# A change to a kernel

A Trainium2 kernel in raw Bass. Each change is traced through the code before it is run; then its result is given, and at the end why.

## The inputs

From the reference program:

~~~python
kernel_name = 'mk_hybrid_d2_jaxref_r8_e9aa1a'
~~~

The reference program's inputs, by name, type and shape:

~~~text
L0_attn_a_x: float32 [8, 512, 128]
L0_attn_a_Wq: float32 [128, 128]
L0_attn_a_bq: float32 [128]
L0_attn_a_Wk: float32 [128, 128]
L0_attn_a_bk: float32 [128]
L0_attn_a_Wv: float32 [128, 128]
L0_attn_a_bv: float32 [128]
L0_attn_a_Wo: float32 [128, 128]
L0_attn_a_bo: float32 [128]
L0_attn_b_W_qkv: float32 [128, 384]
L0_attn_b_u_qkv: float32 [384]
L0_attn_b_sigma_qkv: float32 [1]
L0_attn_b_W_proj: float32 [128, 128]
L0_attn_b_u_proj: float32 [128]
L0_attn_b_sigma_proj: float32 [1]
L0_ffn_Wr: float32 [128, 8]
L0_ffn_W1: float32 [8, 128, 512]
L0_ffn_W2: float32 [8, 512, 128]
L1_attn_a_norm1_w: float32 [128]
L1_attn_a_norm2_w: float32 [128]
L1_attn_a_g_wq: float32 [128, 128]
L1_attn_a_g_kv_down: float32 [128, 32]
L1_attn_a_g_k_up: float32 [32, 32]
L1_attn_a_g_v_up: float32 [32, 32]
L1_attn_a_g_wo: float32 [128, 128]
L1_attn_a_l_wq: float32 [128, 128]
L1_attn_a_l_wk: float32 [128, 32]
L1_attn_a_l_wv: float32 [128, 32]
L1_attn_a_l_wo: float32 [128, 128]
L1_attn_b_Wu: float32 [256, 128]
L1_attn_b_bu: float32 [256]
L1_attn_b_Wv: float32 [256, 128]
L1_attn_b_bv: float32 [256]
L1_attn_b_Wo: float32 [128, 256]
L1_attn_b_bo: float32 [128]
L1_attn_b_zero: float32 [8, 1]
L1_attn_b_pos: float32 [8, 255]
L1_ffn_qweights: int32 [6, 128, 128]
L1_ffn_scales: float32 [6, 128, 8]
L1_ffn_biases: float32 [6, 128]
L1_ffn_lora_a: float32 [6, 32, 128]
L1_ffn_lora_b: float32 [6, 128, 32]
L1_ffn_ln_gamma: float32 [3, 128]
L1_ffn_ln_beta: float32 [3, 128]
~~~

## The kernel

This version passes the check below. Parts that the changes do not touch are left out, as marked.

~~~python
from contextlib import ExitStack
import numpy as np
import concourse.bass as bass
from concourse import mybir
F32 = mybir.dt.float32
BF16 = mybir.dt.bfloat16
FP16 = mybir.dt.float16
I32 = mybir.dt.int32
U32 = mybir.dt.uint32
ALU = mybir.AluOpType
ACT = mybir.ActivationFunctionType
AX = mybir.AxisListType
P = 128
B, S = 8, 512
T = S // P
NT = B * T
H, HD = 16, 8
G = 4
KVH = 4
E, F = 8, 512
# ... lines 21 to 23 left out
FEAT = 2
class Signal:
    def __init__(self, sem, per, lead):
        self.sem, self.per, self.lead = sem, per, lead
    def at(self, n, c=None):
        c = self.per if c is None else c
        return n * self.per + (self.lead * self.per + c)
# ... lines 31 to 39 left out
    def at(self, n, p, c=None):
        c = self.per if c is None else c
        return n * (self.per // 2) + (self.lead * self.per + c - p * (self.per // 2))
# ... lines 43 to 50 left out
    def sb(self, name, shape, dt):
        return self.ctx.enter_context(self.nc.sbuf_tensor(f"{self.name}_{name}", shape, dt))
    def counter(self, name, per=1, lead=0):
        self.sems.append(self.ctx.enter_context(self.nc.semaphore(f"{self.name}_{name}")))
        s = Signal(self.sems[-1], per, lead)
        if lead:
            self.credits.append(s)
        return s
# ... lines 59 to 61 left out
        for sem in s.sems if lead else []:
# ... lines 63 to 65 left out
        for sem in self.sems:
# ... lines 67 to 86 left out
class Steps:
# ... lines 88 to 94 left out
    def end(self):
        assert self.c == self.counted.per, (self.counted.per, self.c)
class Norm:
    PER = {"layer": 2, "rms": 4, "layer_rms": 4}
    def __init__(self, st, res, eps, kind, second=None, second_steps=0, keep=None, out=None):
# ... lines 100 to 107 left out
        self.out = st.sb("normed", [P, 2, T, P], F32) if keep is None and out is None else out
# ... lines 109 to 113 left out
        self.normed = st.counter("normed", 1, 2)
        self.normed2 = st.counter("normed2", 1, 2) if kind == "layer_rms" else self.normed
# ... lines 116 to 155 left out
    def apply(self, dve, n, p, free, free_at):
        dve.wait_ge(self.pool_steps.sem, self.pool_steps.at(n))
        dve.wait_ge(free.sem, free_at)
        dve.wait_ge(self.normed2.sem, self.normed2.at(n - 2))
        if self.also_read is not None:
            dve.wait_ge(self.also_read.sem, self.also_read.at(n - 2))
        for j in range(T):
            x = self.res[:, bass.ds(n * T + j, 1), :].rearrange("p a b -> p (a b)")
            out = self.first_out(n, p, j)
            if self.kind == "rms":
                ins = dve.tensor_scalar(out, x, self.rstd[:, p, j:j + 1], None, ALU.mult)
            else:
                ins = dve.tensor_scalar(out, x, self.mv[:, p, j, 0:1], self.rstd[:, p, j:j + 1],
                                        ALU.subtract, ALU.mult)
        ins.then_inc(self.normed.sem, 1)
    def apply_second(self, act, n, p, free, free_at):
        act.wait_ge(self.normed.sem, self.normed.at(n))
        act.wait_ge(free.sem, free_at)
        for j in range(T):
            ins = act.activation(self.out2[:, p, j, :], self.first_out(n, p, j), ACT.Copy, scale=self.factor[:, p, j:j + 1])
        ins.then_inc(self.normed2.sem, 1)
class Feed:
    def __init__(self, st, k, norm, turned_bank):
        self.norm, self.k, self.bank = norm, k, turned_bank
        self.xT = st.sb("xT", [P, 2, S], F32)
        self.turned = st.counter("turned", 1, 2)
        self.xT_ready = st.counter("xT_ready", 1, 1)
    def vector(self, dve, n, p):
        self.norm.apply(dve, n, p, self.turned, self.turned.at(n - 2))
        self.norm.stats(dve, n + 1, 1 - p)
    def tensor(self, pe, n, p):
# ... lines 187 to 191 left out
        ins.then_inc(self.turned.sem, 1)
    def scalar(self, act, n, p, users, users_at):
        if self.norm.out2 is not None:
            self.norm.apply_second(act, n, p, self.turned, self.turned.at(n - 2))
        act.wait_ge(self.turned.sem, self.turned.at(n))
        act.wait_ge(users.sem, users_at)
        act.activation(self.xT[:, p, :], self.bank, ACT.Copy).then_inc(self.xT_ready.sem, 1)
def linear_attention(nc, k):
    with Stage(nc, "lin") as st:
        norm = Norm(st, k.x, 1e-5, "layer")
        bank = [k.ps[:, i, :] for i in range(8)]
        feed = Feed(st, k, norm, bank[0])
        ps_q, ps_kv, ps_sum, ps_out = bank[1], k.ps[:, 2:4, :], bank[4], bank[7]
        QUOT = P + H
        numden = k.ps[:, 5:7, 0:2 * QUOT].rearrange("p b (j f) -> p b j f", j=2)
        kv_view = ps_kv.rearrange("p b (j f) -> p (b j) f", j=2)
# ... lines 208 to 218 left out
        aT = st.sb("aT", [P, 2, S], F32)
# ... lines 220 to 249 left out
        def _(act):
            def front(n, p):
                feed.scalar(act, n, p, kv_ready, kv_ready.at(n - 2))
                act.wait_ge(q_ready.sem, q_ready.at(n))
                act.wait_ge(phi.sem, phi.at(n - 1))
                act.activation(eq[:, :], ps_q, ACT.Exp, bias=k.bq).then_inc(eq_ready.sem, 1)
                act.wait_ge(kv_ready.sem, kv_ready.at(n))
                act.activation(ek[:, :, :], kv_view[:, :, 0:P], ACT.Exp).then_inc(ek_ready.sem, 1)
                act.wait_ge(sums_ready.sem, sums_ready.at(n - 2))
                act.activation(vone[:, p, :, 0:P], kv_view[:, :, P:2 * P], ACT.Copy).then_inc(v_ready.sem, 1)
            def copy_quotients(n, p):
                act.wait_ge(q_turned.sem, q_turned.at(n))
                act.wait_ge(out_ready.sem, out_ready.at(n - 2))
                act.activation(aT[:, p, :], ps_sum, ACT.Copy).then_inc(aT_ready.sem, 1)
            walk(act, front, copy_quotients)
        @block.tensor
        def _(pe):
            def project(n, p):
                pe.wait_ge(feed.xT_ready.sem, feed.xT_ready.at(n))
# ... lines 269 to 277 stand in the diff
                pe.wait_ge(v_ready.sem, v_ready.at(n))
                pe.wait_ge(aT_ready.sem, aT_ready.at(n - 1))
                for j in range(T):
                    ins = pe.matmul(ps_sum[:, 0:QUOT], phik[:, p, j, :], vone[:, p, j, :], start=(j == 0), stop=(j == T - 1))
                ins.then_inc(sums_ready.sem, 1)
# ... lines 283 to 285 left out
                for j in range(T):
                    ins = pe.matmul(numden[:, j // 2, j % 2, :], phiq[:, p, j * P:(j + 1) * P], kvbd[:, p, :], start=True, stop=True)
                ins.then_inc(numden_ready.sem, 1)
            def output(n, p):
                pe.wait_ge(back_v.sem, back_v.at(n, 3))
# ... lines 291 to 301 stand in the diff
                    feed.tensor(pe, n, p)
                if n_back is not None:
                    sums(n_back, p_back)
                if n is not None:
# ... lines 306 to 312 left out
        def _(dve):
# ... lines 314 to 319 left out
            def phi_k(n, p, steps):
                dve.wait_ge(ek_ready.sem, ek_ready.at(n))
                dve.wait_ge(v_ready.sem, v_ready.at(n))
                steps.did(dve.tensor_scalar(rk[:, :, :], kv_view[:, :, 0:P], 0.0, None, ALU.max))
# ... lines 324 to 332 left out
            def divide(n, p):
# ... lines 334 to 340 left out
                for b in range(2):
                    ins = dve.tensor_tensor(quot[:, 2 * b:2 * b + 2, :].rearrange("p j (h d) -> p j h d", d=HD),
                                            numden[:, b, :, 0:P].rearrange("p j (h d) -> p j h d", d=HD),
                                            rden[:, b, :, :].unsqueeze(3).to_broadcast([P, 2, H, HD]), ALU.mult)
                steps.did(ins)
            def add(n):
                dve.wait_ge(out_ready.sem, out_ready.at(n))
                x = k.x[:, tiles(n), :].rearrange("p a b -> p (a b)")
                dve.tensor_tensor(x, ps_out, x, ALU.add).then_inc(back_v.sem, 1)
            def body(n, p, first=False):
                feed.vector(dve, n, p)
                steps = Steps(dve, phi, n)
                if not first:
# ... lines 354 to 359 left out
            feed.vector(dve, 0, 0)
# ... lines 361 to 387 left out
def experts(nc, k, io, name):
    earlier, k.expert_layers = k.expert_layers, k.expert_layers + 1
    with Stage(nc, name) as st:
# ... lines 391 to 393 left out
        feed = Feed(st, k, norm, bank[0])
        ps_gate = bank[1][:, 0:T * E].rearrange("p (j e) -> p j e", j=T)
        ps_rank = bank[2][:, 0:(T + 1) * E].rearrange("p (j e) -> p j e", e=E)
        ps_turn, ps_hid, ps_out = bank[3:5], bank[5:7], (bank[7], bank[1])
# ... lines 398 to 409 left out
        place = st.sb("place", [P, T, E], F32)
# ... lines 411 to 450 left out
        turned, rT_ready = st.counter("rows_turned"), st.counter("rT_ready", 1, 2)
# ... lines 452 to 505 left out
        def _(pool):
# ... lines 507 to 512 left out
            def scatter(n, p, last=None):
# ... lines 514 to 519 left out
                for j in range(T):
                    if last is not None and j == T - 3:
                        gone(*last)
# ... lines 523 to 525 left out
            def gone(n, p):
# ... lines 527 to 537 left out
            gone(B - 1, 1)
# ... lines 539 to 550 left out
        def _(act):
            def front(n, p):
                feed.scalar(act, n, p, logits_ready, logits_ready.at(n - 2))
            def soft(n, p):
                act.wait_ge(gap_ready.sem, gap_ready.at(n))
                act.activation(e2[:, :], gap[:, :], ACT.Exp).then_inc(e2_ready.sem, 1)
                act.wait_ge(norm.normed.sem, norm.normed.at(n))
# ... lines 558 to 568 left out
        def _(pe):
            def front(n, p):
                feed.tensor(pe, n, p)
                pe.wait_ge(feed.xT_ready.sem, feed.xT_ready.at(n))
                pe.wait_ge(routed.sem, routed.at(n - 1, 1))
                for j in range(T):
                    ins = pe.matmul(ps_gate[:, j, :], feed.xT[:, p, j * P:(j + 1) * P], k.Wr, start=True, stop=True)
                ins.then_inc(logits_ready.sem, 1)
            def rank(n, p):
                pe.wait_ge(routed.sem, routed.at(n, TAKEN))
                pe.matmul(ps_rank, k.before, taken[:, :, :], start=True, stop=True)
                for d in range(1, T + 1):
                    ins = pe.matmul(ps_rank[:, d:T + 1, :], k.onesb, taken[:, 0:T + 1 - d, :], start=False, stop=True,
                                    skip_group_check=True)
# ... lines 583 to 587 left out
            def turn(g, u):
# ... lines 589 to 591 left out
                pe.transpose(ps_turn[u % 2][:, 0:P], rows_in[:, u % RING, 0:P], k.ident).then_inc(turned.sem, 1)
# ... lines 593 to 600 left out
            def project(g, u):
# ... lines 602 to 604 left out
                for c in range(C):
                    ins = pe.matmul(ps_out[u % 2][:, 0:P], hid[:, u % 2, c * P:(c + 1) * P],
# ... lines 607 to 611 left out
        def _(dve):
            def front(n, p):
                feed.vector(dve, n, p)
            def route(n, p):
# ... lines 616 to 626 left out
                dve.tensor_tensor(gap[:, :], best[:, :, 1], best[:, :, 0], ALU.subtract).then_inc(gap_ready.sem, 1)
# ... lines 628 to 630 left out
                iota = k.iota.unsqueeze(1).unsqueeze(1).to_broadcast([P, 2, T, E])
                steps.did(dve.tensor_tensor(hot[:, :, :, :], iota, indexf[:, :, :].unsqueeze(3).to_broadcast([P, 2, T, E]), ALU.is_equal))
# ... lines 633 to 642 left out
                steps.did(dve.tensor_tensor(place[:, :, :], ps_rank[:, 0:T, :],
                                            placed[:, p, :].unsqueeze(1).to_broadcast([P, T, E]), ALU.add))
# ... lines 645 to 685 left out
            def copy_rows(g, u):
                dve.wait_ge(turned.sem, turned.at(step(g, u)))
# ... lines 688 to 726 left out
    return sum(plan(i).chunks for i in range(m))
def grouped_attention(nc, k, io):
    HEADS = H + KVH
    scale = float(np.float32(HD) ** np.float32(-0.5))
    def need(eng, signal, value):
        if value > 0:
            eng.wait_ge(signal.sem, value)
    with Stage(nc, "grp") as st:
# ... lines 735 to 742 left out
        xT = st.sb("xT", [P, S], F32)
# ... lines 744 to 750 left out
        unit = st.sb("unit", [P, T, HEADS * HD], F32)
# ... lines 752 to 760 left out
        aT = st.sb("aT", [P, S], F32)
# ... lines 762 to 770 left out
        normed = st.counter("normed")
# ... lines 772 to 926 left out
        def _(act):
            def copy_xT(m):
                act.wait_ge(x_turned.sem, x_turned.at(m))
                need(act, qkv_ready, qkv_ready.at(m - 1))
                act.activation(xT[:, :], misc[0], ACT.Copy).then_inc(xT_ready.sem, 1)
# ... lines 932 to 935 left out
            def copy_aT(m):
                act.wait_ge(q_turned.sem, q_turned.at(m))
                need(act, out_ready, out_ready.at(m - 1))
                act.activation(aT[:, :], misc[0], ACT.Copy).then_inc(aT_ready.sem, 1)
            def exponent(m, c):
# ... lines 941 to 947 left out
                act.activation(at.pair(pt[:, s % 2, :], pair, seg)[:, :, 0:w], ring[(chunks_before(m) + c) % 2][:, :, 0:w],
                               ACT.Exp, scale=scale).then_inc(exp_done.sem, 1)
# ... lines 950 to 963 left out
        def _(pe):
            def turn_x(m):
                if m < B:
                    pe.wait_ge(normed.sem, normed.at(m))
# ... lines 968 to 1103 left out
        def _(dve):
# ... lines 1105 to 1119 left out
            def apply(m):
                p = m % 2
                dve.wait_ge(powered.sem, powered.at(m, 2))
                src, to = of(k.x, m), of(h, m)
                for j in range(T):
                    ins = dve.tensor_scalar(to[:, j, :], src[:, j, :], mv[:, p, j, 0:1], rstd[:, p, j:j + 1], ALU.subtract, ALU.mult)
                ins.then_inc(normed.sem, 1)
            def copy_xT(m):
                dve.wait_ge(x_turned.sem, x_turned.at(m))
                need(dve, qkv_ready, qkv_ready.at(m - 1))
                dve.tensor_copy(xT[:, :], misc[0]).then_inc(xT_ready.sem, 1)
# ... lines 1131 to 1139 left out
            def even_half(m):
# ... lines 1141 to 1149 left out
                dve.tensor_tensor(re, prod[0][:, :, :, :], prod[1][:, :, :, :], ALU.subtract).then_inc(even.sem, 1)
# ... lines 1151 to 1170 left out
            def units(m):
# ... lines 1172 to 1174 left out
                dve.tensor_tensor(unit[:, :, :].rearrange("p t (h e) -> p (t h) e", e=HD),
                                  rot[:, :, :].rearrange("p t (h e) -> p (t h) e", e=HD),
                                  w0[:, :].unsqueeze(2).to_broadcast([P, T * HEADS, HD]), ALU.mult).then_inc(unit_ready.sem, 1)
            def low_parts(m):
                dve.wait_ge(high.sem, high.at(m))
                dve.tensor_tensor(parts_of(0, 1), whole(0), parts_of(0, 0), ALU.subtract)
                dve.tensor_tensor(parts_of(1, 1), whole(1), parts_of(1, 0), ALU.subtract).then_inc(low.sem, 1)
# ... lines 1182 to 1205 left out
            def copy_aT(m):
                dve.wait_ge(q_turned.sem, q_turned.at(m))
                need(dve, out_ready, out_ready.at(m - 1))
                dve.tensor_copy(aT[:, :], misc[0]).then_inc(aT_ready.sem, 1)
# ... lines 1210 to 1281 left out
def soft_attention(nc, k):
# ... lines 1283 to 1288 left out
    scale = float(np.float32(HD) ** np.float32(-0.5))
# ... lines 1290 to 1292 left out
    def need(eng, signal, value):
        if value > 0:
            eng.wait_ge(signal.sem, value)
    with Stage(nc, "soft") as st:
# ... lines 1297 to 1301 left out
        entry = st.sb("entry", [P, 2, T, P], F32)
        xT = st.sb("xT", [P, 2, S], F32)
# ... lines 1304 to 1316 left out
        aT = st.sb("aT", [P, S], F32)
# ... lines 1318 to 1324 left out
        normed = st.counter("normed")
# ... lines 1326 to 1394 left out
        def _(sp):
            def load(m):
# ... lines 1397 to 1402 left out
                for first, last, done in (0, 4, loaded[i][0]), (4, PAIRS2, loaded[i][1]):
                    for row, count in ((0, 1), (1, 2), (3, 3)):
                        for at, b in ((0, 0), (64, 1)):
                            sp.dma_start(qst[at + HD * row:at + HD * (row + count), i, first:last, :], to_q[m, b, 0:HD * count, first:last, :]).then_inc(done.sem, 16)
                    for at, b in ((0, 0), (64, 1)):
                        sp.dma_start(kst[at:at + 48, i, first:last, :], to_k[m, b, :, first:last, :]).then_inc(done.sem, 16)
                        sp.dma_start(qst[at + 48:at + 51, i, first:last, :], k.zeros[:, first:last, :]).then_inc(done.sem, 16)
# ... lines 1410 to 1415 left out
        def _(pool):
# ... lines 1417 to 1423 left out
            def low_part(m, which):
                pool.wait_ge(middle.sem, middle.at(m, which + 1))
                pool.tensor_tensor(parts[:, m % 2, which, 2, :], rest[:, which, :], parts[:, m % 2, which, 1, :], ALU.subtract).then_inc(low.sem, 1)
# ... lines 1427 to 1458 left out
        def _(act):
            def copy_xT(m):
                act.wait_ge(x_turned.sem, x_turned.at(m))
                need(act, v_ready, v_ready.at(m - 2))
                act.activation(xT[:, m % 2, :], bank[HALF_B if m == 1 else HALF_A], ACT.Copy).then_inc(xT_ready.sem, 1)
# ... lines 1464 to 1489 left out
            def fill(i):
                zeros, ones = k.zero_row.bitcast(BF16)[:, 0:PAIRS2 * S], k.one_row.bitcast(BF16)[:, 0:PAIRS2 * S]
                for b in range(2):
                    act.dma_start(qst[64 * b + 51:64 * b + 64, i, :, :].rearrange("p r t -> p (r t)"), zeros.to_broadcast([13, PAIRS2 * S])).then_inc(stacks_set[i].sem, 16)
                    act.dma_start(kst[64 * b + 48:64 * b + 64, i, :, :].rearrange("p r t -> p (r t)"), ones.to_broadcast([16, PAIRS2 * S])).then_inc(stacks_set[i].sem, 16)
            def exponent(n, c):
# ... lines 1496 to 1500 left out
                act.activation(LATENT.pair(pt[:, s % 2, :], pair, seg)[:, :, 0:w], ring[second_turn(n, c) % RING3][:, :, 0:w],
                               ACT.Exp, scale=scale).then_inc(exp_done.sem, 1)
# ... lines 1503 to 1506 left out
            def copy_aT(n):
                act.wait_ge(q_turned.sem, q_turned.at(n))
                need(act, out_ready, out_ready.at(n - 1))
                act.activation(aT[:, :], sums[1], ACT.Copy).then_inc(aT_ready.sem, 1)
# ... lines 1511 to 1559 left out
        def _(pe):
            def turn_x(m):
                pe.wait_ge(normed.sem, normed.at(m))
# ... lines 1563 to 1569 left out
                for j in range(T):
                    ins = pe.transpose(o[:, j * P:(j + 1) * P], entry[:, m % 2, j, :], k.ident)
                ins.then_inc(x_turned.sem, 1)
            def project(m, which):
# ... lines 1574 to 1579 left out
                pe.matmul(project_bank(m, which), k.Wqkv_s[:, which * P:(which + 1) * P], xT[:, m % 2, :],
                          start=True, stop=True).then_inc(qk_ready.sem, 1)
            def project_v(m):
# ... lines 1583 to 1587 left out
                for j in range(T):
                    ins = pe.matmul(o[:, j * P:(j + 1) * P], xT[:, m % 2, j * P:(j + 1) * P], k.Wqkv_s[:, 2 * P:3 * P], start=True, stop=True)
                ins.then_inc(v_ready.sem, 1)
            def first_scores(n, d):
# ... lines 1592 to 1600 left out
                for x, (tile, at, keys) in enumerate(QUERY_TILES[seg]):
                    for b in range(2):
                        pe.matmul(o[:, b, at:at + keys], qst[64 * b:64 * b + 64, i, rs, tile * P:(tile + 1) * P],
                                  kst[64 * b:64 * b + 64, i, rs, 0:keys], start=(x == 0), stop=True, skip_group_check=True)
                at, w = MASKED[seg]
                mask = k.causal_q if w == P else k.causal_q.unsqueeze(1).to_broadcast([P, 2, P])
                for b in range(2):
                    ins = pe.matmul(o[:, b, at:at + w], k.identb, mask, start=False, stop=True, skip_group_check=True)
# ... lines 1609 to 1626 left out
            def exponents(n, c):
# ... lines 1628 to 1634 left out
                for x, (j, col, w) in enumerate(LATENT.segs[seg]):
                    for b in range(2):
                        ins = pe.matmul(ring[t % RING3][:, b, col:col + w], kst[64 * b:64 * b + 64, i, rs, j * P:(j + 1) * P],
                                        qst[64 * b:64 * b + 64, i, rs, j * P:j * P + w], start=(x == 0), stop=True, skip_group_check=True)
                ins.then_inc(weighed.sem, 1)
            def values(n, s, i):
                half, par = s // 2, s % 2
                for x, (j, q, seg, a, w, ready) in enumerate(LATENT.pieces[i]):
# ... lines 1643 to 1651 left out
                    for g in range(G):
                        ins = pe.matmul(sums[half][32 * g:32 * g + 32, q:q + w], vpad[:, n % 2, par, j, 4 * half + g, :],
                                        LATENT.head(pt[:, s % 2, :], g, seg, a, w), start=(par == i == x == 0), stop=True, skip_group_check=True)
# ... lines 1655 to 1677 left out
            def output(n):
# ... lines 1679 to 1681 left out
                for j in range(T):
                    ins = pe.matmul(sums[0][:, j * P:(j + 1) * P], aT[:, j * P:(j + 1) * P], k.Wproj_s[:, :], start=True, stop=True)
# ... lines 1684 to 1727 left out
        def _(dve):
            def stats(m):
# ... lines 1730 to 1735 left out
                need(dve, normed, normed.at(m - 2))
# ... lines 1737 to 1739 left out
            def apply(m):
                dve.wait_ge(powered.sem, powered.at(m))
                need(dve, x_turned, x_turned.at(m - 2))
                for j in range(T):
                    ins = dve.tensor_scalar(entry[:, m % 2, j, :], k.x[:, m * T + j, :], mv[:, m % 2, j, 0:1], rstd[:, m % 2, j:j + 1],
                                            ALU.subtract, ALU.mult)
                ins.then_inc(normed.sem, 1)
            def rest_part(m, which):
                dve.wait_ge(high.sem, high.at(m, which + 1))
                need(dve, low, low.at(m - 1, which + 1))
                dve.tensor_tensor(rest[:, which, :], project_bank(m, which), parts[:, m % 2, which, 0, :], ALU.subtract).then_inc(rest_ready.sem, 1)
# ... lines 1751 to 1759 left out
            def split_maxima(n, half):
# ... lines 1761 to 1766 left out
                dve.scalar_tensor_tensor(mrest[:, :, :, :], mx[:, :, half, :, :], -1.0, to[0], ALU.mult, ALU.subtract).then_inc(m_split.sem, 1)
# ... lines 1768 to 1770 left out
                dve.tensor_tensor(to[2], mrest[:, :, :, :], to[1], ALU.subtract).then_inc(m_split.sem, 1)
            def divide(n, half):
# ... lines 1773 to 1778 left out
                dve.tensor_tensor(quotient[:, :, 64 * half:64 * half + 64].rearrange("p t (s d) -> p t s d", d=HD),
                                  both[:, :, :, 0:HD], rden[:, :, :].unsqueeze(3).to_broadcast([P, T, 8, HD]), ALU.mult).then_inc(divided.sem, 1)
# ... lines 1781 to 1786 left out
            apply(0)
            apply(1)
# ... lines 1789 to 1793 left out
            apply(2)
# ... lines 1795 to 1799 left out
            for n in range(B):
                for c in range(PASS):
# ... lines 1802 to 1805 left out
                    if n + 3 < B and c == 2:
                        apply(n + 3)
# ... lines 1808 to 1820 left out
                    if c == 20:
                        divide(n, 0)
            divide(B - 1, 1)
            add(B - 1)
def feed_forward(nc, k, name):
# ... lines 1826 to 1831 stand in the diff
    with Stage(nc, name) as st:
        bank = [k.ps[:, i, :] for i in range(8)]
        ps_x, ps_y, ps_z, ps_h = bank[0], bank[1:4], bank[4:6], bank[6:8]
        h = st.sb("h", [P, B, S], F32)
        entry = st.sb("entry", [P, 2, T, P], F32)
        z = st.sb("z", [P, 2, T, P], F32)
        yT = st.sb("yT", [P, 2, S], F32)
# ... lines 1839 to 1844 stand in the diff
        pin = st.sb("pin", [P, T], F32)
        rstd = st.sb("urstd", [P, 2, T], F32)
# ... lines 1847 to 1853 stand in the diff
        first_ready = st.counter("first_ready")
        stats = st.counter("unit_stats", 2)
        power = st.counter("unit_power", 2)
        z_ready = st.counter("z_ready")
        z_turned = st.counter("z_turned")
        gelu_ready = st.counter("gelu_ready")
        second_ready = st.counter("second_ready")
        h_added = st.counter("h_added")
        back_turned = st.counter("back_turned")
        x_added = st.counter("x_added")
        block = st.block()
        @block.gpsimd
        def _(pool):
            pool.memset(minus_half[:, :], -0.5).then_inc(half_set.sem, 1)
            pool.wait_ge(half_set.sem, 1)
            def entry_power(b):
                pool.wait_ge(x_stats.sem, x_stats.at(b))
                need(pool, x_power, x_power.at(b - 1))
                pool.tensor_scalar(xpin[:, :], xmv[:, b % 2, :, 1], 1e-5, None, ALU.add).then_inc(x_power.sem, 1)
# ... lines 1873 to 1878 stand in the diff
                pool.tensor_scalar(pin[:, :], mv[:, u % 2, :, 1], 1e-5, None, ALU.add).then_inc(power.sem, 1)
# ... lines 1880 to 1893 stand in the diff
            def scale(u):
                act.wait_ge(power.sem, power.at(u))
                need(act, z_turned, z_turned.at(u - 2))
                for j in range(T):
                    ins = act.activation(z[:, u % 2, j, :], ps_y[u % Y][:, j * P:(j + 1) * P], ACT.Copy, scale=rstd[:, u % 2, j:j + 1])
                ins.then_inc(z_ready.sem, 1)
            def gelu(u):
                act.wait_ge(z_turned.sem, z_turned.at(u))
# ... lines 1902 to 1930 stand in the diff
                for j in range(T):
                    ins = pe.matmul(y[:, j * P:(j + 1) * P], h[:, b, j * P:(j + 1) * P], k.lin[:, 2 * l, :], start=False, stop=True,
                                    skip_group_check=True)
                ins.then_inc(first_ready.sem, 1)
            def turn_z(u):
                pe.wait_ge(z_ready.sem, z_ready.at(u))
                need(pe, gelu_ready, gelu_ready.at(u - 2))
                for j in range(T):
                    ins = pe.transpose(ps_z[u % 2][:, j * P:(j + 1) * P], z[:, u % 2, j, :], k.ident)
                ins.then_inc(z_turned.sem, 1)
# ... lines 1941 to 1966 stand in the diff
                need(dve, x_stats, x_stats.at(b - 1))
                for j in range(T):
# ... lines 1969 to 1986 stand in the diff
                for j in range(T):
                    ins = dve.bn_stats(sums[:, j, :], ps_y[u % Y][:, j * P:(j + 1) * P])
                ins.then_inc(stats.sem, 1)
                dve.wait_ge(stats.sem, stats.at(u, 1))
                need(dve, power, power.at(u - 2))
                for j in range(T):
                    ins = dve.bn_aggr(mv[:, u % 2, j, :], sums[:, j, :])
# ... lines 1994 to 2020 stand in the diff
        minus_one = st.sb("minus_one", [P, T], F32)
        def rms_factor(steps, pool, p):
            ms = norm.ms[:, :]
            steps.did(pool.tensor_tensor(ms, ms, half[:, :], ALU.pow))
# ... lines 2025 to 2030 left out
        feed = Feed(st, k, norm, bank[0])
        ps_uv, ps_out = bank[1:5], bank[5:7]
        vT = st.sb("vT", [P, FEAT, B, S], F32)
        uT = st.sb("uT", [P, 2, FEAT, S], F32)
        mixed = st.sb("mixed", [P, FEAT, S], F32)
        gated = st.sb("gated", [P, 2, FEAT, S], F32)
# ... lines 2037 to 2040 left out
        taps = [st.counter(f"taps{c}", 1) for c in range(FEAT)]
        gated_ready = st.counter("gated_ready", FEAT, 2)
        out_ready = st.counter("out_ready", 1, 2)
        x_added = st.counter("x_added", 1, 2)
# ... lines 2045 to 2056 left out
        def _(pool):
# ... lines 2058 to 2061 left out
            def back(n, p):
                hold(pool, norm.normed.sem, norm.normed.at(n))
# ... lines 2064 to 2067 left out
        def _(act):
            def front(n, p):
                feed.scalar(act, n, p, uv_ready, uv_ready.at(n - 2))
                for c in range(2 * FEAT):
                    act.wait_ge(uv_ready.sem, uv_ready.at(n, c + 1))
                    if c == 0:
                        act.wait_ge(gated_ready.sem, gated_ready.at(n - 2))
                    to = uT[:, p, c, :] if c < FEAT else vT[:, c - FEAT, n, :]
                    act.activation(to, ps_uv[c], ACT.Silu, bias=k.buv[:, c:c + 1]).then_inc(silu_ready.sem, 1)
            batches(front, lambda n, p: None)
        @block.tensor
        def _(pe):
            def front(n, p):
                feed.tensor(pe, n, p)
                pe.wait_ge(feed.xT_ready.sem, feed.xT_ready.at(n))
                for c in range(2 * FEAT):
# ... lines 2084 to 2096 stand in the diff
        def _(dve):
            counts = [0] * FEAT
            def did(c, ins):
                ins.then_inc(taps[c].sem, 1)
                counts[c] += 1
            def add(n, p):
# ... lines 2103 to 2105 left out
                dve.tensor_tensor(x, ps_out[p], x, ALU.add).then_inc(x_added.sem, 1)
            def back(n, p):
                dve.wait_ge(silu_ready.sem, silu_ready.at(n))
                dve.wait_ge(gated_ready.sem, gated_ready.at(n - 1))
                for lag in range(n + 1):
                    for c in range(FEAT):
                        scale = k.coef[:, c * B + lag:c * B + lag + 1]
                        if lag:
                            dve.wait_ge(taps[c].sem, counts[c])
                            did(c, dve.scalar_tensor_tensor(mixed[:, c, :], vT[:, c, n - lag, :], scale, mixed[:, c, :], ALU.mult, ALU.add))
                        else:
                            did(c, dve.tensor_scalar(mixed[:, c, :], vT[:, c, n, :], scale, None, ALU.mult))
                dve.wait_ge(out_ready.sem, out_ready.at(n - 2))
                for c in range(FEAT):
                    dve.wait_ge(taps[c].sem, counts[c])
                    dve.tensor_tensor(gated[:, p, c, :], mixed[:, c, :], uT[:, p, c, :], ALU.mult).then_inc(gated_ready.sem, 1)
# ... lines 2122 to 2124 left out
            batches(lambda n, p: feed.vector(dve, n, p), back)
# ... lines 2126 to 2128 left out
for _name, _width in [("WqT", P), ("WkvT", 2 * P), ("WoT", P), ("bq", 1), ("Wqkv", 3 * P), ("WqkvT", 3 * P),
                      ("u_qkv", 3), ("Wproj", P), ("WprojT", P), ("u_proj", 1), ("sig_qkv", 1), ("sig_proj", 1),
                      ("Wr", E), ("g_wq", P), ("g_wo", P), ("l_wqkv", P + 2 * KVH * HD), ("l_wo", P),
                      ("norm1", 1), ("norm2", 1), ("WuvT", 4 * P), ("buv", 4), ("WtoT", 2 * P), ("coef", FEAT * B),
                      ("gamma", 3), ("beta", 3), ("b_second", 3), ("scales", 6 * 8),
# ... lines 2134 to 2145 left out
def setup(nc, k, ctx, io):
    def sb(name, shape, dt):
        return ctx.enter_context(nc.sbuf_tensor(name, shape, dt))
    k.x = sb("x", [P, NT + 2 * T, P], F32)
    k.ps = ctx.enter_context(nc.psum_tensor("ps", [P, 8, 512], F32))
# ... lines 2151 to 2153 left out
    k.onesb = sb("onesb", [P, P], BF16)[:, :]
    k.causal_q = sb("causal_q", [P, P], BF16)[:, :]
    k.causal_k = sb("causal_k", [P, P], BF16)[:, :]
    k.before = sb("before", [P, P], BF16)[:, :]
# ... lines 2158 to 2166 left out
    k.lin = sb("lin", [P, 6, P], F32)
# ... lines 2168 to 2172 left out
    k.WkvT = w["WkvT"]
    k.WoT = w["WoT"]
# ... lines 2175 to 2192 left out
    k.WtoT = w["WtoT"]
    k.coef = w["coef"]
    k.gamma = w["gamma"]
    k.beta = w["beta"]
# ... lines 2197 to 2210 left out
    k.bkv_rows = r["bkv"]
    k.bo_rows = r["bo"]
    k.b_first_rows = r["b_first"]
    k.bto_rows = r["bto"]
    with Stage(nc, "setup") as st:
# ... lines 2216 to 2254 left out
        def _(sp):
# ... lines 2256 to 2259 left out
            for tile, name in ((k.identb, "identb"), (k.onesb, "onesb"), (k.causal_q, "causal_q"),
# ... lines 2261 to 2268 left out
        def _(pool):
# ... lines 2270 to 2273 left out
            pool.tensor_tensor(rest[:, 0, :], row[:, :], rows[0:1, :], ALU.subtract).then_inc(rests.sem, 1)
            hold(pool, split.sem, 2)
            pool.tensor_tensor(rest[:, 1, :], rest[:, 0, :], part[:, :], ALU.subtract).then_inc(rests.sem, 1)
# ... lines 2277 to 2325 left out
        def _(dve):
# ... lines 2327 to 2332 left out
            dve.tensor_tensor(biases, biases, row_mean[:, :].unsqueeze(2).to_broadcast([1, 3, P]), ALU.subtract).then_inc(row_centred.sem, 1)
# ... lines 2334 to 2341 left out
            scales = k.scales.unsqueeze(2).to_broadcast([P, 6 * 8, 16])
# ... lines 2343 to 2376 left out
            dve.tensor_copy(k.lin[:, 1:6:2, :], lins[:, 1:6:2, :])
# ... lines 2378 to 2380 left out
            did(dve.tensor_tensor(k.lin[:, 0:6:2, :], lins[:, 0:6:2, :], lin_mean[:, :].unsqueeze(2).to_broadcast([P, 3, P]), ALU.subtract))
# ... lines 2382 to 2391 left out
STAGES = ["lin", "moe1", "soft", "moe2", "grouped", "ffn1", "toep", "ffn2"]
def hybrid_kernel(nc, io, out, stages=None):
    todo = STAGES if stages is None else stages
    k = Kept()
    with ExitStack() as ctx:
# ... lines 2397 to 2399 left out
        if "lin" in todo:
# ... lines 2401 to 2512 left out
~~~

## The check

Each version is built for the chip and then run in the instruction-level simulator with its race detector on. The run must end, and the outputs must be finite and agree with the reference within bounds. A version can fail by a data race, a semaphore race, a deadlock, NaN or inf, wrong values, a read of memory that it has not written, or a refusal by the build. The simulator fills memory that was never written with NaN and refuses most reads of bytes that still belong to an earlier tile.

## Change 1, to the kernel above

~~~diff
--- before.py
+++ after.py
@@ -269,9 +269,10 @@
                 pe.wait_ge(phi.sem, phi.at(n - 1))
                 pe.matmul(ps_q, k.WqT, feed.xT[:, p, :], start=True, stop=True).then_inc(q_ready.sem, 1)
                 pe.wait_ge(v_ready.sem, v_ready.at(n - 1))
-                for j in range(T):
-                    pe.matmul(kv_view[:, j, :], feed.xT[:, p, j * P:(j + 1) * P], k.WkvT, start=True, stop=False)
-                    ins = pe.matmul(kv_view[:, j, :], k.onesb, k.bkv_rows, start=False, stop=True)
+                for b in range(2):
+                    pe.matmul(ps_kv[:, b, :], k.onesb, k.bkv_rows.unsqueeze(1).to_broadcast([P, 2, 2 * P]), start=True, stop=True)
+                for j in range(T):
+                    ins = pe.matmul(kv_view[:, j, :], feed.xT[:, p, j * P:(j + 1) * P], k.WkvT, start=False, stop=True, skip_group_check=True)
                 ins.then_inc(kv_ready.sem, 1)
             def sums(n, p):
                 pe.wait_ge(phi.sem, phi.at(n))
@@ -291,11 +292,10 @@
                 for j in range(T):
                     ins = pe.transpose(ps_sum[:, j * P:(j + 1) * P], quot[:, j, :], k.ident)
                 ins.then_inc(q_turned.sem, 1)
+                pe.matmul(ps_out, k.onesb, k.bo_rows.unsqueeze(1).to_broadcast([P, T, P]), start=True, stop=True)
                 pe.wait_ge(aT_ready.sem, aT_ready.at(n))
                 for j in range(T):
-                    o = ps_out[:, j * P:(j + 1) * P]
-                    pe.matmul(o, aT[:, p, j * P:(j + 1) * P], k.WoT, start=True, stop=False)
-                    ins = pe.matmul(o, k.onesb, k.bo_rows, start=False, stop=True)
+                    ins = pe.matmul(ps_out[:, j * P:(j + 1) * P], aT[:, p, j * P:(j + 1) * P], k.WoT, start=False, stop=True, skip_group_check=True)
                 ins.then_inc(out_ready.sem, 1)
             def body(n, p, n_back, p_back):
                 if n is not None:
@@ -1826,6 +1826,12 @@
     BLOCKS = 3
     UNITS = BLOCKS * B
     Y = 3
+    ORDER = [(0, 0), (0, 1), (0, 2), (0, 3), (0, 4), (1, 0), (0, 5), (1, 1), (0, 6), (1, 2), (0, 7), (1, 3),
+             (2, 0), (1, 4), (2, 1), (1, 5), (2, 2), (1, 6), (1, 7), (2, 3), (2, 4), (2, 5), (2, 6), (2, 7)]
+    assert sorted(ORDER) == [(l, b) for l in range(BLOCKS) for b in range(B)]
+    place = {unit: u for u, unit in enumerate(ORDER)}
+    enters = {place[0, b]: b for b in range(B)}
+    leaves = {place[BLOCKS - 1, b]: b for b in range(B)}
     def need(eng, signal, value):
         if value > 0:
             eng.wait_ge(signal.sem, value)
@@ -1839,6 +1845,7 @@
         bn = st.sb("bn", [P, T, 6], F32)
         xmv = st.sb("xmv", [P, 2, T, 2], F32)
         xpin = st.sb("xpin", [P, T], F32)
+        xshift = st.sb("xshift", [P, 2, T], F32)
         xrstd = st.sb("xrstd", [P, 2, T], F32)
         sums = st.sb("sums", [P, T, 6], F32)
         mv = st.sb("umv", [P, 2, T, 2], F32)
@@ -1847,7 +1854,7 @@
         minus_half = st.sb("minus_half", [P, T], F32)
         half_set = st.counter("half_set")
         x_stats = st.counter("x_stats", 2)
-        x_power = st.counter("x_power", 2)
+        x_power = st.counter("x_power", 4)
         normed = st.counter("normed")
         turned = st.counter("turned")
         h_set = st.counter("h_set")
@@ -1873,6 +1880,10 @@
                 pool.wait_ge(x_power.sem, x_power.at(b, 1))
                 need(pool, normed, normed.at(b - 2))
                 pool.tensor_tensor(xrstd[:, b % 2, :], xpin[:, :], minus_half[:, :], ALU.pow).then_inc(x_power.sem, 1)
+                pool.wait_ge(x_power.sem, x_power.at(b, 2))
+                pool.tensor_scalar(xpin[:, :], xmv[:, b % 2, :, 0], -1.0, None, ALU.mult).then_inc(x_power.sem, 1)
+                pool.wait_ge(x_power.sem, x_power.at(b, 3))
+                pool.tensor_tensor(xshift[:, b % 2, :], xpin[:, :], xrstd[:, b % 2, :], ALU.mult).then_inc(x_power.sem, 1)
             def unit_power(u):
                 pool.wait_ge(stats.sem, stats.at(u))
                 need(pool, power, power.at(u - 1))
@@ -1880,14 +1891,21 @@
                 pool.wait_ge(power.sem, power.at(u, 1))
                 need(pool, z_ready, z_ready.at(u - 2))
                 pool.tensor_tensor(rstd[:, u % 2, :], pin[:, :], minus_half[:, :], ALU.pow).then_inc(power.sem, 1)
-            entry_power(0)
-            entry_power(1)
+            for b in range(3):
+                entry_power(b)
             for u in range(UNITS):
-                if u + 2 < B:
-                    entry_power(u + 2)
                 unit_power(u)
+                if u + 4 in enters and enters[u + 4] > 2:
+                    entry_power(enters[u + 4])
         @block.scalar
         def _(act):
+            def apply(b):
+                act.wait_ge(x_power.sem, x_power.at(b))
+                need(act, turned, turned.at(b - 2))
+                for j in range(T):
+                    ins = act.activation(entry[:, b % 2, j, :], k.x[:, b * T + j, :], ACT.Identity, bias=xshift[:, b % 2, j:j + 1],
+                                         scale=xrstd[:, b % 2, j:j + 1])
+                ins.then_inc(normed.sem, 1)
             def copy_in(b):
                 act.wait_ge(turned.sem, turned.at(b))
                 act.activation(h[:, b, :], ps_x, ACT.Copy).then_inc(h_set.sem, 1)
@@ -1902,29 +1920,36 @@
                 need(act, second_ready, second_ready.at(u - 2))
                 act.activation(yT[:, u % 2, :], ps_z[u % 2], ACT.Gelu, bias=k.beta[:, u // B:u // B + 1],
                                scale=k.gamma[:, u // B:u // B + 1]).then_inc(gelu_ready.sem, 1)
+            apply(0)
+            apply(1)
             copy_in(0)
+            apply(2)
             copy_in(1)
             for t in range(UNITS + 2):
                 if 0 <= t - 1 < UNITS:
                     scale(t - 1)
-                if t + 2 < B:
-                    copy_in(t + 2)
+                if t + 2 in enters and enters[t + 2] > 1:
+                    copy_in(enters[t + 2])
                 if t >= 2:
                     gelu(t - 2)
+                if t + 3 in enters and enters[t + 3] > 2:
+                    apply(enters[t + 3])
         @block.tensor
         def _(pe):
             def turn_in(b):
                 pe.wait_ge(normed.sem, normed.at(b))
                 need(pe, h_set, h_set.at(b - 1))
+                gone = sum(1 for u in leaves if u + 4 < place[0, b] - 3)
+                need(pe, x_added, x_added.at(gone - 1))
                 for j in range(T):
                     ins = pe.transpose(ps_x[:, j * P:(j + 1) * P], entry[:, b % 2, j, :], k.ident)
                 ins.then_inc(turned.sem, 1)
             def first(u):
-                l, b = u // B, u % B
+                l, b = ORDER[u]
                 if l == 0:
                     pe.wait_ge(h_set.sem, h_set.at(b))
                 else:
-                    pe.wait_ge(h_added.sem, h_added.at(u - B))
+                    pe.wait_ge(h_added.sem, h_added.at(place[l - 1, b]))
                 need(pe, z_ready, z_ready.at(u - Y))
                 y = ps_y[u % Y]
                 pe.matmul(y, k.onesb, k.b_first_rows[:, l * P:(l + 1) * P].unsqueeze(1).to_broadcast([P, T, P]), start=True, stop=True)
@@ -1941,26 +1966,31 @@
             def second(u):
                 pe.wait_ge(gelu_ready.sem, gelu_ready.at(u))
                 need(pe, h_added, h_added.at(u - 2))
-                pe.matmul(ps_h[u % 2], k.lin[:, 2 * (u // B) + 1, :], yT[:, u % 2, :], start=True, stop=True).then_inc(second_ready.sem, 1)
+                pe.matmul(ps_h[u % 2], k.lin[:, 2 * ORDER[u][0] + 1, :], yT[:, u % 2, :], start=True, stop=True).then_inc(second_ready.sem, 1)
             def turn_out(b):
-                pe.wait_ge(h_added.sem, h_added.at(UNITS - B + b))
+                pe.wait_ge(h_added.sem, h_added.at(place[BLOCKS - 1, b]))
                 need(pe, x_added, x_added.at(b - 1))
+                come = sum(1 for u in enters if u - 3 <= place[BLOCKS - 1, b] + 4)
+                pe.wait_ge(h_set.sem, h_set.at(come - 1))
                 for j in range(T):
                     ins = pe.transpose(ps_x[:, j * P:(j + 1) * P], h[:, b, j * P:(j + 1) * P], k.ident)
                 ins.then_inc(back_turned.sem, 1)
             turn_in(0)
             turn_in(1)
-            for t in range(-1, UNITS + 4):
-                if t + 1 < UNITS:
-                    first(t + 1)
+            first(0)
+            for t in range(UNITS + 5):
                 if 0 <= t - 3 < UNITS:
                     second(t - 3)
                 if 0 <= t - 2 < UNITS:
                     turn_z(t - 2)
-                if 2 <= t + 3 < B:
-                    turn_in(t + 3)
-                if t - 4 >= UNITS - B and t - 4 < UNITS:
-                    turn_out(t - 4 - (UNITS - B))
+                if t + 1 < UNITS:
+                    first(t + 1)
+                if t == 0:
+                    turn_in(2)
+                if t + 3 in enters and enters[t + 3] > 2:
+                    turn_in(enters[t + 3])
+                if t - 4 in leaves:
+                    turn_out(leaves[t - 4])
         @block.vector
         def _(dve):
             def entry_stats(b):
@@ -1969,18 +1999,10 @@
                     ins = dve.bn_stats(bn[:, j, :], k.x[:, b * T + j, :])
                 ins.then_inc(x_stats.sem, 1)
                 dve.wait_ge(x_stats.sem, x_stats.at(b, 1))
-                need(dve, normed, normed.at(b - 2))
                 need(dve, x_power, x_power.at(b - 2))
                 for j in range(T):
                     ins = dve.bn_aggr(xmv[:, b % 2, j, :], bn[:, j, :])
                 ins.then_inc(x_stats.sem, 1)
-            def apply(b):
-                dve.wait_ge(x_power.sem, x_power.at(b))
-                need(dve, turned, turned.at(b - 2))
-                for j in range(T):
-                    ins = dve.tensor_scalar(entry[:, b % 2, j, :], k.x[:, b * T + j, :], xmv[:, b % 2, j, 0:1], xrstd[:, b % 2, j:j + 1],
-                                            ALU.subtract, ALU.mult)
-                ins.then_inc(normed.sem, 1)
             def unit_stats(u):
                 dve.wait_ge(first_ready.sem, first_ready.at(u))
                 need(dve, stats, stats.at(u - 1))
@@ -1994,27 +2016,23 @@
                 ins.then_inc(stats.sem, 1)
             def add_h(u):
                 dve.wait_ge(second_ready.sem, second_ready.at(u))
-                b, l = u % B, u // B
+                l, b = ORDER[u]
                 dve.scalar_tensor_tensor(h[:, b, :], ps_h[u % 2], k.b_second[:, l:l + 1], h[:, b, :], ALU.add, ALU.add).then_inc(h_added.sem, 1)
             def add_x(b):
                 dve.wait_ge(back_turned.sem, back_turned.at(b))
                 x = k.x[:, b * T:(b + 1) * T, :].rearrange("p a b -> p (a b)")
                 dve.tensor_tensor(x, ps_x, x, ALU.add).then_inc(x_added.sem, 1)
-            for b in range(3):
+            for b in range(4):
                 entry_stats(b)
-                if b:
-                    apply(b - 1)
-            for t in range(UNITS + 5):
+            for t in range(UNITS + 6):
                 if t < UNITS:
                     unit_stats(t)
-                if t + 2 < B:
-                    apply(t + 2)
-                if t + 3 < B:
-                    entry_stats(t + 3)
                 if 0 <= t - 3 < UNITS:
                     add_h(t - 3)
-                if t - 5 >= UNITS - B and t - 5 < UNITS:
-                    add_x(t - 5 - (UNITS - B))
+                if t + 5 in enters and enters[t + 5] > 3:
+                    entry_stats(enters[t + 5])
+                if t - 5 in leaves:
+                    add_x(leaves[t - 5])
 def token_mixer(nc, k, name="mix"):
     with Stage(nc, name) as st:
         half = st.sb("half", [P, T], F32)
@@ -2084,13 +2102,13 @@
                     pe.wait_ge(silu_ready.sem, silu_ready.at(n - 1, c + 1))
                     pe.matmul(ps_uv[c], k.WuvT[:, c * P:(c + 1) * P], feed.xT[:, p, :], start=True, stop=True).then_inc(uv_ready.sem, 1)
             def back(n, p):
-                pe.wait_ge(gated_ready.sem, gated_ready.at(n))
                 pe.wait_ge(x_added.sem, x_added.at(n - 2))
-                for j in range(T):
-                    o = ps_out[p][:, j * P:(j + 1) * P]
-                    for c in range(FEAT):
-                        pe.matmul(o, gated[:, p, c, j * P:(j + 1) * P], k.WtoT[:, c * P:(c + 1) * P], start=(c == 0), stop=False)
-                    ins = pe.matmul(o, k.onesb, k.bto_rows, start=False, stop=True)
+                pe.matmul(ps_out[p], k.onesb, k.bto_rows.unsqueeze(1).to_broadcast([P, T, P]), start=True, stop=True)
+                for c in range(FEAT):
+                    pe.wait_ge(gated_ready.sem, gated_ready.at(n, c + 1))
+                    for j in range(T):
+                        ins = pe.matmul(ps_out[p][:, j * P:(j + 1) * P], gated[:, p, c, j * P:(j + 1) * P], k.WtoT[:, c * P:(c + 1) * P],
+                                        start=False, stop=True, skip_group_check=True)
                 ins.then_inc(out_ready.sem, 1)
             batches(front, back)
         @block.vector
~~~

### Trace

1. Hunks, in diff order.
 - `linear_attention` project: the bias is now one 512-column matmul per bank of `ps_kv` (banks 2, 3) with `start=True`. The four data matmuls follow with `start=False`.
 - `linear_attention` output: the bias goes into `ps_out` (bank 7) before the `aT_ready` wait, and the data matmuls accumulate on it.
 - `feed_forward` tables: `ORDER`, `place`, `enters` and `leaves` are added.
 - `feed_forward` buffers: `xshift` [P,2,T] is added and `x_power` goes from 2 to 4 per batch.
 - Pool: two more operations in `entry_power`, and a new calling schedule.
 - ACT: `apply` moves here from DVE as Identity with bias and scale, with a new schedule.
 - PE: `turn_in`, `first`, `second` and `turn_out` use the tables, and the loop is reordered.
 - DVE: `apply` leaves, and a `normed` wait leaves `entry_stats`; the schedule of `entry_stats`, `add_h` and `add_x` changes.
 - `token_mixer` back: the bias comes first (banks 5, 6), then a `gated_ready` wait per feature.

2. `ps_kv`. `k.bkv_rows.unsqueeze(1).to_broadcast([P, 2, 2 * P])` streams 2*256 = 512 columns into one bank, which is the matmul limit. Does a later `start=False` matmul add? The Trainium skill's PSUM page says that the first flagged matmul clears the bits of the whole bank and sets those of the columns it writes. All 512 are set, so the two 256-column data matmuls of each bank add. Both the bias and the data matmuls sit behind `phi.at(n - 1)` and `v_ready.at(n - 1)`, where the old first write stood, so the readers of batch n-1 are covered by the same two waits.

3. `ps_out`, bank 7. Could the early bias overwrite data that `add(n-1)` still reads? `output` opens with `pe.wait_ge(back_v.sem, back_v.at(n, 3))`, and `add` increments `back_v`. If its period is 4 (its declaration is left out), the value for n exceeds everything of batch n-1, the add included. The bias follows this wait on PE. No fault is visible.

4. `token_mixer`. `ps_out[p]` is guarded by `x_added.at(n - 2)`, which now stands ahead of the bias matmul. `gated_ready.at(n, c + 1)` is 2n+4+c+1. DVE increments for c=0 and then c=1, so value 2n+5 means feature 0 is written, and 2n+6 both. No other flagged matmul into this bank intervenes inside `back`.

5. The tables of `feed_forward`, by hand. `ORDER` starts (0,0),(0,1),(0,2),(0,3),(0,4),(1,0),(0,5),(1,1),(0,6),(1,2),(0,7). Therefore `enters` = {0:0, 1:1, 2:2, 3:3, 4:4, 6:5, 8:6, 10:7}. `leaves` = {12:0, 14:1, 16:2, 19:3, 20:4, 21:5, 22:6, 23:7}.

6. PE entry calls: `turn_in(0)`, `turn_in(1)` up front, `turn_in(2)` at t=0. With `enters[t + 3] > 2`: t=0 gives 3, t=1 gives 4, t=3 gives 5, t=5 gives 6, t=7 gives 7. All eight appear, in order.

7. ACT entry calls: `apply` 0, 1, 2 up front, then by `t + 3`: t=0 gives 3, t=1 gives 4, t=3, 5, 7 give 5, 6, 7. `copy_in` 0 and 1 up front, then by `t + 2`: t=0, 1, 2, 4, 6, 8 give 2 to 7. Complete. `apply` reads `xshift` and `xrstd` behind `x_power.at(b)`, which is all four Pool steps, so their writer is ordered before the read.

8. Pool entry calls: `for b in range(3)` issues 0, 1, 2. The loop issues `entry_power(enters[u + 4])` when it exceeds 2. Batch 3 has place 3, which would need u = -1, and the loop starts at u=0. u=0 looks up place 4 and issues batch 4; u=2, 4, 6 issue 5, 6, 7. Is batch 3 issued anywhere else? The printed Pool body has no other call, so `entry_power(3)` is never issued.

9. DVE entry calls: `for b in range(4)` issues 0 to 3. In the loop `enters[t + 5] > 3`: batch 4 has place 4, which would need t = -1. t=0 looks up place 5, which is not in `enters`; t=1 looks up 6 and issues batch 5. So `entry_stats(4)` is never issued either.

10. Consequence, with values. `x_stats` has period 2, so four calls reach 8.
 - Pool, u=0: after `unit_power(0)` comes `entry_power(4)`, which opens with `x_stats.at(4)` = 4*2+2 = 10. Its next need, `x_power.at(3)` = 16, also exceeds the 12 that batches 0 to 2 produce.
 - DVE, t=1: `entry_stats(5)` has `need(dve, x_stats, x_stats.at(b - 1))` = at(4) = 10. DVE alone increments `x_stats`, and stands at 8.
 - ACT, t=0: `apply(3)` waits for `x_power.at(3)` = 16, while the Pool queue is at 12.
 - PE, t=0: `turn_in(3)` waits for `normed.at(3)` = 4, while ACT has delivered 3.
 Every one of these values can come only from an engine that is itself stopped. Unit 1 may still proceed; no schedule gets past these waits.

11. Does anything before the stop fail otherwise? `xpin` is reused by the two new Pool operations, each behind the previous step's `x_power` count, 2 and 3. `xmv[:, b % 2]` is rewritten only after `x_power.at(b - 2)`, by which time the mean has been read for the shift. `xrstd` and `xshift` slots are rewritten after `normed.at(b - 2)`. `entry` is rewritten after `turned.at(b - 2)`. `ps_x` alternates through `h_set.at(b - 1)`. These early trips look ordered.

12. A second fault later: `gelu` keeps `k.beta[:, u // B:u // B + 1]` and the matching gamma. Unit 5 is layer 1 but takes column 0; units 8 and 10 are layer 0 but take column 1; 7, 12, 14, 17 and 18 are off too. If the columns of `gamma` and `beta` differ, the values are wrong. The values of the inputs are not printed. It lies beyond the stop in any case.

13. `turn_out`: `come` counts all eight entries for every leaving batch, so `h_set.at(7)` = 8 is asked for; `gone` is 0 throughout. `turn_out(0)` is at t=16, after the last `turn_in` at t=7. This interleaving of `ps_x` would be sound if it were reached.

14. Weighing. The bias hunks close. In `feed_forward` two batches fall between the prologue and the loop: Pool skips batch 3 and DVE skips batch 4. The waits for `x_power` 16 and `x_stats` 10 can never be met, on any schedule, and this comes before the possible gelu column error at unit 5. The forecast is a hang in the first feed-forward stage.

Verdict before the run: it deadlocks (chance of passing: 2 in 100).

### Result

The version deadlocked.

~~~text
DeadlockException: Deadlock detected!
simulate(): machine quiescent with 9 timeline(s) still parked — deadlock:
  Core 0: DVE waits for an instruction of its own.
  The program has branches, so an instruction said to be still to come may never run.
  Core 0: DVE is stuck at I-19841 (BNStats, kernel.py:1999): ffn1_x_stats (Sem172) is 8 and must be >= 10. DVE I-19844 (BNStats, kernel.py:1999) would add 1, but comes 3 instructions after this wait, on the same engine; 5 more instructions would add to it.
  Core 0: PE is stuck at I-19327 (EventSemaphore, just before kernel.py:1945): ffn1_normed (Sem170) is 3 and must be >= 4. ACT I-19048 (Activation, kernel.py:1906) would add 1, but comes 4 instructions after I-19044, where ACT is stuck; 4 more instructions would add to it.
  Core 0: PL is stuck at I-18843 (EventSemaphore, just before kernel.py:1879): ffn1_x_stats (Sem172) is 8 and must be >= 10. DVE I-19844 (BNStats, kernel.py:1999) would add 1, but comes 3 instructions after I-19841, where DVE is stuck; 5 more instructions would add to it.
  Core 0: SP is stuck at I-20212 (EventSemaphore): barrier_Pool_Activation_PE_DVE_SP_release (Sem97) is 0 and must be >= 1. PL I-20215 (EventSemaphore, just before kernel.py:67) would add 4, but comes 118 instructions after I-18843, where PL is stuck; 7 more 
~~~

## Trying a fix

Steps 8 to 10 found it: `ffn1_x_stats` 8 against 10 on DVE and Pool lacks `entry_stats(4)`; `ffn1_normed` 3 against 4 on PE lacks `entry_power(3)`. Both prologues need one batch more. Step 12's `gelu` columns must follow `ORDER`. The message is cut in SP's line.

~~~diff
--- before.py
+++ after.py
@@ -1892,5 +1892,5 @@
                 need(pool, z_ready, z_ready.at(u - 2))
                 pool.tensor_tensor(rstd[:, u % 2, :], pin[:, :], minus_half[:, :], ALU.pow).then_inc(power.sem, 1)
-            for b in range(3):
+            for b in range(4):
                 entry_power(b)
             for u in range(UNITS):
@@ -1919,6 +1919,7 @@
                 act.wait_ge(z_turned.sem, z_turned.at(u))
                 need(act, second_ready, second_ready.at(u - 2))
-                act.activation(yT[:, u % 2, :], ps_z[u % 2], ACT.Gelu, bias=k.beta[:, u // B:u // B + 1],
-                               scale=k.gamma[:, u // B:u // B + 1]).then_inc(gelu_ready.sem, 1)
+                l = ORDER[u][0]
+                act.activation(yT[:, u % 2, :], ps_z[u % 2], ACT.Gelu, bias=k.beta[:, l:l + 1],
+                               scale=k.gamma[:, l:l + 1]).then_inc(gelu_ready.sem, 1)
             apply(0)
             apply(1)
@@ -2023,5 +2024,5 @@
                 x = k.x[:, b * T:(b + 1) * T, :].rearrange("p a b -> p (a b)")
                 dve.tensor_tensor(x, ps_x, x, ALU.add).then_inc(x_added.sem, 1)
-            for b in range(4):
+            for b in range(5):
                 entry_stats(b)
             for t in range(UNITS + 6):
~~~

Each engine now issues batches 0 to 7 once, in order. The longer prologues need only `x_power.at(2)` on DVE and `normed.at(1)` on Pool, both reached without any unit. Followed through the loops, later waits point to earlier work, and every layer's `first` comes after the `second` it needs. No tile is added. The remaining risk is a race or wrong value in the parts the deadlock hid, `token_mixer` among them. Chance of passing: 89 in 100.

The patched version passed the check.

The pass confirms both prologue gaps closed, a cure; the version was not run on a chip. The `gelu` columns were not tested alone. "need only" is false: `entry_power(3)` and `entry_stats(4)` also wait for `x_stats.at(3)`, and `entry_power(3)` for `x_power.at(2)`. `unit_stats(0)` and `unit_power(0)` now queue behind one more batch.

## Why change 1 failed

The deciding rule comes from the code's counts: a wait never ends if increments that it needs are not issued, or stand behind it on its own queue or behind another wait that never ends. Before the change, Pool's `u + 2` and DVE's `t + 3` continued their prologues without a gap. A chip would hang too: the Trainium skill's page "Debugging Trainium Hangs" lists unsatisfiable semaphore waits as a cause.

The trace in hindsight. Steps 8, 9 and 10 decided it and hold. Step 10's `x_power` values, 12 against 16, are recounted from the code, since the message shown does not print that wait.

Step 12's list of units recounts correctly, and the patched version indexes both columns by `ORDER[u][0]`. The effect of the old columns was not run alone.

Step 3 rested on a period of `back_v` that is left out and marked so. The patched version keeps the bias-first matmuls of steps 2 to 4, and they passed in the simulator as part of the whole.

To carry over. When a loop's index is replaced by a table lookup with an offset, list which items the prologue issues and which the loop issues, engine by engine, and check that every item appears once before trusting any wait value.
